# A change to a kernel

A Trainium2 kernel in raw Bass. Each change is traced through the code before it is run; then its result is given, and at the end why.

## The inputs

From the reference program:

~~~python
kernel_name = 'mk_xattn_ffn_d2_seqx_r4_8812b3'
~~~

The reference program's inputs, by name, type and shape:

~~~text
x: float32 [4, 512, 512]
ctx_1024: float32 [4, 512, 256]
L0_xattn_in_proj_w: float32 [512, 256]
L0_xattn_conv_w: float32 [512, 4]
L0_xattn_conv_b: float32 [512]
L0_xattn_x_proj_w: float32 [48, 512]
L0_xattn_dt_proj_w: float32 [512, 16]
L0_xattn_dt_proj_b: float32 [512]
L0_xattn_A_log: float32 [512, 16]
L0_xattn_D: float32 [512]
L0_ffn_router_w: float32 [512, 8]
L0_ffn_gate_w: float32 [8, 512, 512]
L0_ffn_up_w: float32 [8, 512, 512]
L0_ffn_down_w: float32 [8, 512, 512]
L0_ffn_shared_gate_w: float32 [512, 512]
L0_ffn_shared_up_w: float32 [512, 512]
L0_ffn_shared_down_w: float32 [512, 512]
L1_xattn_in_proj_w: float32 [512, 256]
L1_xattn_conv_w: float32 [512, 1, 4]
L1_xattn_conv_b: float32 [512]
L1_xattn_x_proj_w: float32 [48, 512]
L1_xattn_dt_proj_w: float32 [512, 16]
L1_xattn_dt_proj_b: float32 [512]
L1_xattn_A_log: float32 [512, 16]
L1_xattn_D: float32 [512]
L1_ffn_gate_w: float32 [8, 512]
L1_ffn_shared_gate_w: float32 [1, 512]
L1_ffn_shared_gate_up_w: float32 [2816, 512]
L1_ffn_shared_down_w: float32 [512, 1408]
L1_ffn_w13: float32 [8, 704, 512]
L1_ffn_w2: float32 [8, 512, 352]
~~~

## The kernel

This version passes the check below. Parts that the changes do not touch are left out, as marked.

~~~python
from contextlib import ExitStack
import concourse.bass as bass
from concourse import mybir
F32 = mybir.dt.float32
I32 = mybir.dt.int32
U32 = mybir.dt.uint32
ALU = mybir.AluOpType
ACT = mybir.ActivationFunctionType
AX = mybir.AxisListType.X
P = 128
B, L, D = 4, 512, 512
T = B * L // P
NJ = D // P
DC = 256 // P
NS, NR, NTAP = 16, 16, 4
E = 8
DK = D // P
FS = 1408
SUB, FSUB = 4, FS // 4
NCHUNK = FS // P
class Moe:
    def __init__(self, k):
        self.k = k
        self.F = (512, 352)[k]
        self.choices = (1, 2)[k]
        self.chunks = [(f, min(P, self.F - f)) for f in range(0, self.F, P)]
        self.tiles = self.choices * T + E - 1
        self.tiles += self.tiles % 2
        self.sets = (1, 2)[k]
        self.NL = (E, E + 1)[k]
def at_least(eng, sem, n):
    if not (isinstance(n, int) and n <= 0):
        eng.wait_ge(sem, n)
def in_pairs(eng, n, body):
    body(0, 0)
    body(1, 1)
    with eng.Fori(1, n // 2 - 1) as i:
        body(i * 2, 0)
        body(i * 2 + 1, 1)
    body(n - 2, 0)
    body(n - 1, 1)
# ... lines 42 to 46 left out
class Chain:
    def __init__(self, eng, sem, per=0, turn=0, base=0):
        self.eng, self.sem, self.n, self.turn, self.per, self.base = eng, sem, 0, turn, per, base
# ... lines 50 to 55 left out
def program(nc, x, ctxT, mix, moe0, moe1, out):
    ctx = ExitStack()
    with ctx:
        def sb(name, shape, dt=F32):
            return ctx.enter_context(nc.sbuf_tensor(name, shape, dt))
        held = []
        def sem(name):
            held.append(nc.alloc_semaphore(name=name))
            return held[-1]
        def clear_semaphores():
            nc.all_engine_barrier()
            nc.clear_and_free_semaphores(held)
            nc.all_engine_barrier()
            held.clear()
        def dram(name, shape, dt=F32):
            return nc.dram_tensor(name, shape, dt, kind="Internal").ap()
        X = sb("X", [P, T, D])
        Y = sb("Y", [P, T, L])
        big = sb("big", [P, DK * 2 * FS + NCHUNK * D])
# ... lines 75 to 79 left out
        W = sb("W", [P, 12 * 512])
# ... lines 81 to 85 left out
        zb = [W[:, 512 * i:512 * (i + 1)] for i in range(2)]
        zth = [W[:, 1024 + 512 * i:1024 + 512 * (i + 1)] for i in range(2)]
        vb = [W[:, 2048 + 512 * i:2048 + 512 * (i + 1)] for i in range(4)]
        dtwT = sb("dtwT", [P, D])
        xds = sb("xds", [P, B, L])
        cw = sb("cw", [P, NJ, NTAP])
        cbias = sb("cbias", [P, NJ])
# ... lines 93 to 99 stand in the diff
        du = [wk(2), wk(3)]
        dBu = [wk(4), wk(5)]
# ... lines 102 to 108 stand in the diff
        zero = wk(0)
        slot = sb("slot", [P, 2, T], I32)
        wgt = sb("wgt", [P, 3, T])
        eid = sb("eid", [1, 40], I32)
        bank = [ctx.enter_context(nc.psum_tensor(f"bank{i}", [P, 512], F32)) for i in range(8)]
        bc_d = dram("bc_d", [2 * B, 32, L])
        sh_d = dram("sh_d", [T, P, D])
        moes = [Moe(0), Moe(1)]
# ... lines 117 to 119 left out
        def stage_setup():
            s_x, s_z, s_c, s_zero = sem("x_in"), sem("const_set"), sem("const_done"), sem("zeroed")
            with nc.Block() as block:
                @block.sync
                def _(sp):
                    sp.dma_start(X[:, :, :], x.rearrange("(t p) d -> p t d", p=P)).then_inc(s_x, 16)
                    sp.wait_ge(s_z, 2)
                    for k in range(2):
                        n = moes[k].tiles
                        sp.dma_start(xs_d[k].rearrange("(t p) d -> p t d", p=P),
                                     zero.unsqueeze(1).broadcast_to([P, n, D])).then_inc(s_zero, 16)
                    sp.wait_ge(s_x, 16)
                    sp.wait_ge(s_zero, 32)
                @block.gpsimd
                def _(pool):
                    nc.gpsimd.memset(ident[:, :], 0.0).then_inc(s_z, 1)
# ... lines 136 to 141 stand in the diff
                    pool.wait_ge(s_c, 1)
        def stage_proj(k):
            m = mix[k]
            n = f"p{k}_"
            w_in, ctx_in = sem(n + "weights_in"), sem(n + "ctx_in")
            xp_done, xpad_done, conv_done = sem(n + "xp_done"), sem(n + "xpad_done"), sem(n + "conv_done")
            th_done, u_done, xd_done, xds_done = sem(n + "th_done"), sem(n + "u_done"), sem(n + "xd_done"), sem(n + "xds_done")
            bc_out, chain, expa, pad0 = sem(n + "bc_out"), sem(n + "chain"), sem(n + "exp_a"), sem(n + "pad0")
            XP, XD = [bank[0], bank[1]], bank[2]
            with nc.Block() as block:
                @block.sync
                def _(sp):
                    sp.dma_start(winT, m["in_proj"].rearrange("(c p) e -> p c e", p=P)).then_inc(w_in, 16)
                    sp.dma_start(cx, ctxT.rearrange("b (c p) l -> p b c l", p=P)).then_inc(ctx_in, 16)
                    sp.dma_start(xprT, m["x_proj"].rearrange("(j p) r -> p j r", p=P)).then_inc(w_in, 16)
                    sp.wait_ge(pad0, 4)
                    sp.dma_start(dtwT[0:NR, :], m["dt_proj"]).then_inc(w_in, 16)
                    sp.dma_start(cw[:, :, :], m["conv_w"].rearrange("(j p) w -> p j w", p=P)).then_inc(w_in, 16)
# ... lines 160 to 168 left out
                def _(pe):
# ... lines 170 to 177 left out
                    def batch(b):
                        for j in range(NJ):
                            at_least(pe, xpad_done, b * NJ + j - 1)
                            for c in range(DC):
                                last = nc.tensor.matmul(XP[j % 2][:, :], winT[:, c, j * P:(j + 1) * P], cx[:, b, c, :],
# ... lines 183 to 189 left out
                def _(pool):
                    nc.gpsimd.memset(dtwT[:, :], 0.0).then_inc(pad0, 1)
                    nc.gpsimd.memset(xds[:, :, :], 0.0).then_inc(pad0, 1)
# ... lines 193 to 212 left out
                def _(dve):
# ... lines 214 to 222 left out
                    def batch(b):
# ... lines 224 to 228 left out
                        for j in range(NJ):
# ... lines 230 to 233 left out
                            for w in range(1, NTAP):
                                ins = nc.vector.scalar_tensor_tensor(cv[j % 2], xpad[j % 2][:, w:w + L], cw[:, j, w:w + 1],
# ... lines 236 to 238 left out
                            ins.then_inc(conv_done, 1)
# ... lines 240 to 244 left out
        def scan_stage(k, side, pair):
            n = f"s{k}_"
            B_in, C_in = [sem(n + f"B_in{c}") for c in range(4)], [sem(n + f"C_in{c}") for c in range(4)]
            dt_done, pre_read, t_done, sp_l = sem(n + "dt_done"), sem(n + "dt_read"), sem(n + "exp_done"), sem(n + "log_done")
            poly_done, delta_done, du_done = sem(n + "poly_done"), sem(n + "delta_done"), sem(n + "du_done")
            dA_done, dBu_done, scan_done, hC_done = sem(n + "dA_done"), sem(n + "dBu_done"), sem(n + "scan_done"), sem(n + "hC_done")
            sum_done, y_done, picked, tmp_done = sem(n + "sum_done"), sem(n + "y_done"), sem(n + "picked"), sem(n + "tmp_done")
            H, YS = bank[0:4], bank[4]
# ... lines 253 to 258 stand in the diff
                    if ring[(v - d) % sums] == ring[v]:
                        return d
            def nxt(b, j):
                if isinstance(b, int) and b * NJ + j == B * NJ - 1:
                    return None
                return (b, j + 1) if j < NJ - 1 else (b + 1, 0)
            def loads(sp):
                def chunk(b, c):
                    src = bc_d[b + k * B]
                    sp.dma_start(Bb[:, 4 * c:4 * c + 4, :], src[4 * c:4 * c + 4, :].partition_broadcast(P)).then_inc(B_in[c], 16)
                    sp.dma_start(Cb[:, 4 * c:4 * c + 4, :], src[NS + 4 * c:NS + 4 * c + 4, :].partition_broadcast(P)).then_inc(C_in[c], 16)
# ... lines 270 to 314 left out
            def scalar(act):
# ... lines 316 to 335 left out
                def batch(b):
                    for j in range(NJ):
                        for i in range(NS):
# ... lines 339 to 342 left out
                            nc.scalar.activation(H[i % 4][:, :], delta[j % 2], ACT.Exp,
                                                 scale=An[:, j, i:i + 1]).then_inc(dA_done, 1)
                            if y_at + 3 <= i <= y_at + 5 and nxt(b, j):
                                prep(*nxt(b, j), i - y_at - 3)
                            side.step("act", act, b, j * NS + i)
                in_batches(act, batch)
                side.after("act", act)
            def pool_du(pool, b, j):
                g = b * NJ + j
                pool.wait_ge(delta_done, g + 1)
                nc.gpsimd.tensor_tensor(du[j % 2], delta[j % 2], Y[:, g, :], ALU.mult).then_inc(du_done, 1)
            def gpsimd(pool):
                pool_du(pool, 0, 0)
                def batch(b):
                    for j in range(NJ):
                        for i in range(NS):
                            s = b * 64 + j * 16 + i
                            if j == 0 and i % 4 == 0:
# ... lines 361 to 366 stand in the diff
                                pool_du(pool, *nxt(b, j))
                            side.step("pool", pool, b, j * NS + i)
                in_batches(pool, batch)
                side.after("pool", pool)
            def dve_poly(dve, b, j):
                dve.wait_ge(sp_l, b * NJ + j + 1)
                nc.vector.scalar_tensor_tensor(poly, poly, 13.0 / 16.0, expo, ALU.add, ALU.mult).then_inc(poly_done, 1)
            def dve_pick(j):
                nc.vector.copy_predicated(logp, du[j % 2].bitcast(U32), poly).then_inc(picked, 1)
            def dve_delta(dve, b, j):
                dve.wait_ge(picked, b * NJ + j + 1)
                nc.vector.tensor_tensor(delta[j % 2], logp, delta[j % 2], ALU.add).then_inc(delta_done, 1)
            def dve_hC(dve, b, j, i):
# ... lines 380 to 384 left out
                if i % per == 0:
                    at_least(dve, sum_done, g * sums + v - before(v) + 1)
                    nc.vector.tensor_tensor(hC[ring[v]], H[i % 4][:, :], Cb[:, i, :], ALU.mult).then_inc(hC_done, 1)
                else:
                    at_least(dve, hC_done, s - 1)
                    nc.vector.tensor_tensor(hC[2], H[i % 4][:, :], Cb[:, i, :], ALU.mult).then_inc(tmp_done, 1)
                    dve.wait_ge(tmp_done, g * sums + v + 1)
                    dve.wait_ge(hC_done, s)
                    nc.vector.tensor_tensor(hC[ring[v]], hC[ring[v]], hC[2], ALU.add).then_inc(hC_done, 1)
            def dve_y(dve, b, j):
                g = b * NJ + j
                dve.wait_ge(sum_done, (g + 1) * sums)
                nc.vector.scalar_tensor_tensor(Y[:, g, :], Y[:, g, :], dsk[:, j:j + 1], YS[:, :],
                                               ALU.mult, ALU.add).then_inc(y_done, 1)
            def vector(dve):
                dve_poly(dve, 0, 0)
                dve.wait_ge(poly_done, 1)
                dve_pick(0)
                dve_delta(dve, 0, 0)
                def batch(b):
                    for j in range(NJ):
                        for i in range(NS):
# ... lines 407 to 412 stand in the diff
                            dve.wait_ge(dBu_done, s + 1)
                            nc.vector.tensor_tensor_scan(H[i % 4][:, :], H[i % 4][:, :], dBu[i % 2], 0.0,
                                                         ALU.mult, ALU.add).then_inc(scan_done, 1)
                            if i:
                                dve_hC(dve, b, j, i - 1)
                            elif not start:
                                dve_hC(dve, *last_group, NS - 1)
                            if i == y_at and not (isinstance(b, int) and b * NJ + j == 0):
# ... lines 421 to 438 left out
        def stage_stats(name):
            chain, ve, sd, rs = sem(name + "chain"), sem(name + "var_eps"), sem(name + "sqrt"), sem(name + "rstd")
# ... lines 441 to 453 left out
                def _(act):
                    act.wait_ge(ve, 1)
                    nc.scalar.activation(rstdx[:, :, 0], rstd[:, :, 0], ACT.Sqrt).then_inc(sd, 1)
        def stage_gate(k):
            n = f"g{k}_"
            z_done, th_done, g_done, v_done = sem(n + "z_done"), sem(n + "th_done"), sem(n + "g_done"), sem(n + "v_done")
            tr_done, x_done = sem(n + "tr_done"), sem(n + "x_done")
            with nc.Block() as block:
# ... lines 462 to 482 left out
                def _(act):
                    def batch(b):
                        for j in range(NJ):
                            t = b * NJ + j
                            act.wait_ge(z_done, t + 1)
                            at_least(act, g_done, t - 1)
                            nc.scalar.activation(zth[j % 2], zb[j % 2], ACT.Tanh).then_inc(th_done, 1)
                    in_batches(act, batch)
                @block.tensor
                def _(pe):
                    def batch(b):
                        pe.wait_ge(v_done, (b + 1) * NJ)
                        for i in range(NJ):
                            t = b * NJ + i
                            at_least(pe, x_done, t - 1)
                            for j in range(NJ):
                                last = nc.tensor.transpose(bank[i % 2][:, j * P:(j + 1) * P], vb[j][:, i * P:(i + 1) * P], ident[:, :])
                            last.then_inc(tr_done, 1)
                    in_batches(pe, batch)
        xn = [wk(0), wk(1)]
        xT = [wk(2), wk(3)]
# ... lines 504 to 511 stand in the diff
            if k == 0:
                return [W[:, 2048 * i:2048 * (i + 1)].rearrange("p (c f) -> p c f", c=DK) for i in range(3)]
            R = W if q == 0 else Y[:, :, :].rearrange("p t l -> p (t l)")
            gu = R[:, 0:DK * 2 * F].rearrange("p (c f) -> p c f", c=DK)
            dn = R[:, DK * 2 * F:DK * 2 * F + 3 * D].rearrange("p (c n) -> p c n", c=3)
            return [gu[:, :, 0:F], gu[:, :, F:2 * F], dn]
        def expert_sems(n):
            names = ("xn_done xtr_done xT_done g_done u_done s_done h_done htr_done hT_done d_done yo_done "
                     "y_out lg_done lg_read chain").split()
            return {a: sem(n + a) for a in names}
        def pe_transpose_x(pe, S, t, q, xn_step=1):
            pe.wait_ge(S["xn_done"], (t + 1) * xn_step) if xn_step == 1 else pe.wait_ge(S["xn_in"][q], (t - q) * 8 + 16)
            at_least(pe, S["xT_done"], t)
            for c in range(DK):
                last = nc.tensor.transpose(TX[:, c * P:(c + 1) * P], xn[q][:, c * P:(c + 1) * P], ident[:, :])
            last.then_inc(S["xtr_done"], 1)
        def pe_logits(pe, S, t, q, NL):
            at_least(pe, S["lg_read"], t)
            for c in range(DK):
                last = nc.tensor.matmul(LGB[:, 0:NL], xT[q][:, c * P:(c + 1) * P], rw[:, c * NL:(c + 1) * NL],
                                        start=c == 0, stop=c == DK - 1)
            last.then_inc(S["lg_done"], 1)
        def act_copy_xT(act, S, t, q):
            act.wait_ge(S["xtr_done"], t + 1)
            at_least(act, S["u_done"], t - 1)
            nc.scalar.copy(xT[q], TX[:, :]).then_inc(S["xT_done"], 1)
        def act_tanh(act, S, t, q, F):
            act.wait_ge(S["g_done"], t + 1)
            at_least(act, S["htr_done"], t - 1)
            nc.scalar.activation(sg[q][:, 0:F], G_[q][:, 0:F], ACT.Tanh, scale=0.5).then_inc(S["s_done"], 1)
        def dve_h(dve, S, t, q, F):
            dve.wait_ge(S["s_done"], t + 1)
            nc.vector.scalar_tensor_tensor(sg[q][:, 0:F], sg[q][:, 0:F], 1.0, G_[q][:, 0:F], ALU.add,
                                           ALU.mult).then_inc(S["chain"], 1)
            dve.wait_ge(S["chain"], t + 1)
            dve.wait_ge(S["u_done"], t + 1)
            nc.vector.scalar_tensor_tensor(sg[q][:, 0:F], sg[q][:, 0:F], 0.5, U_[q][:, 0:F], ALU.mult,
                                           ALU.mult).then_inc(S["h_done"], 1)
        def pe_gate_up(pe, S, t, q, w, F):
            pe.wait_ge(S["xT_done"], t + 1)
            at_least(pe, S["h_done"], t - 1)
            for dst, wm, done in ((G_[q], w[0], "g_done"), (U_[q], w[1], "u_done")):
                if "w_in" in S:
                    pe.wait_ge(*S["w_in"](t, q, done))
                for c in range(DK):
                    last = nc.tensor.matmul(dst[:, 0:F], xT[q][:, c * P:(c + 1) * P], wm[:, c, :],
                                            start=c == 0, stop=c == DK - 1)
                last.then_inc(S[done], 1)
        def pe_down(pe, S, t, q, w, chunks):
            pe.wait_ge(S["h_done"], t + 1)
            at_least(pe, S["hT_done"], t)
            for c, (f0, fn) in enumerate(chunks):
                last = nc.tensor.transpose(TH[0:fn, c * P:(c + 1) * P], sg[q][:, f0:f0 + fn], ident[:, :])
# ... lines 565 to 569 left out
            for c, (f0, fn) in enumerate(chunks):
                last = nc.tensor.matmul(YD[:, :], hT[q][0:fn, c * P:(c + 1) * P], w[2][0:fn, c, :],
                                        start=c == 0, stop=c == len(chunks) - 1)
            last.then_inc(S["d_done"], 1)
        def act_copy_hT(act, S, t, q, chunks):
            act.wait_ge(S["htr_done"], t + 1)
# ... lines 576 to 578 left out
            ins = nc.scalar.copy(hT[q][:, 0:n], TH[:, 0:n])
            if len(full) < len(chunks):
                fn = chunks[-1][1]
                ins.then_inc(S["hT_part"], 1)
                ins = nc.scalar.copy(hT[q][0:fn, n:n + P], TH[0:fn, n:n + P])
                act.wait_ge(S["hT_part"], t + 1)
            ins.then_inc(S["hT_done"], 1)
        def act_copy_y(act, S, t, q):
            act.wait_ge(S["d_done"], t + 1)
            at_least(act, S["y_out"][q], (t - q) * 8)
            nc.scalar.copy(yo[q], YD[:, :]).then_inc(S["yo_done"], 1)
        def is_last(t, n):
# ... lines 591 to 661 stand in the diff
            w_in = sem("f1_weights_in")
            NL = E + 1
            yf = Y[:, :, :].rearrange("p t l -> p (t l)")
            hF = [yf[:, FS * q:FS * (q + 1)] for q in range(2)]
            hFT = [yf[:, FS * (2 + q):FS * (3 + q)] for q in range(2)]
            parts = [(0, 4), (4, 4), (8, 3)]
            with nc.Block() as block:
                @block.sync
                def _(sp):
                    sp.dma_start(rw[:, 0:DK * NL].rearrange("p (c e) -> p c e", c=DK), w["router"].rearrange("(c p) e -> p c e", p=P)).then_inc(w_in, 16)
                    sp.dma_start(sgu, w["shared_gate_up"].rearrange("(c p) f -> p c f", p=P)).then_inc(w_in, 16)
                    sp.dma_start(sdw, w["shared_down"].rearrange("(c p) n -> p c n", p=P)).then_inc(w_in, 16)
                    def body(t, q):
                        sp.wait_ge(S["yo_done"], t + 1)
                        sp.dma_start(sh_d[t], yo[q]).then_inc(S["y_out"][q], 16)
# ... lines 677 to 680 left out
                def _(dve):
                    def norm(t, q):
                        at_least(dve, S["xtr_done"], t - 1)
                        nc.vector.tensor_scalar(xn[q], X[:, t, :], mv[:, t, 0:1], rstd[:, t, 0:1],
                                                ALU.subtract, ALU.mult).then_inc(S["xn_done"], 1)
                    def body(t, q):
# ... lines 687 to 701 left out
                        nc.vector.tensor_copy(lg[:, t, 0:NL], LGB[:, 0:NL]).then_inc(S["lg_read"], 1)
# ... lines 703 to 705 left out
                    def copy_xT(t, q):
                        act.wait_ge(S["xtr_done"], t + 1)
                        at_least(act, S["lg_done"], t - 1)
                        nc.scalar.copy(xT[q], TX[:, :]).then_inc(S["xT_done"], 1)
# ... lines 710 to 772 left out
        def stage_route(k):
            M = moes[k]
# ... lines 775 to 809 left out
                def _(pe):
                    pe.wait_ge(io, 5)
                    pe.wait_ge(pfx, 1)
                    nc.tensor.matmul(bank[0][:, 0:TE], below, ohs, start=True, stop=True)
                    nc.tensor.matmul(bank[1][:, 0:TE], ones, ohs, start=True, stop=True).then_inc(pfx, 1)
                @block.scalar
                def _(act):
                    act.wait_ge(ex, 1)
                    nc.scalar.activation(exb, exb, ACT.Exp).then_inc(ex, 1)
# ... lines 819 to 890 left out
            xn_done, sc_out, ex, ex2 = sem(n + "xn_done"), [sem(n + f"scattered{q}") for q in range(2)], sem(n + "exp"), sem(n + "sig")
# ... lines 892 to 895 left out
                    def body(t, q):
                        at_least(dve, sc_out[q], (t - q) * 8 * NC)
                        nc.vector.tensor_scalar(xn[q], X[:, t, :], mv[:, t, 0:1], scale[:, t, 0:1],
                                                ALU.subtract, ALU.mult).then_inc(xn_done, 1)
# ... lines 900 to 908 left out
                    def _(act):
                        nc.scalar.activation(wgt[:, 2, :], lg[:, :, E], ACT.Exp, scale=-1.0).then_inc(ex, 1)
# ... lines 911 to 921 left out
        def stage_experts(k, w):
            M = moes[k]
            N, F, chunks, NB = M.tiles, M.F, M.chunks, M.sets
            S = expert_sems(f"e{k}_")
            S["y_out"] = [sem(f"e{k}_y_out{q}") for q in range(2)]
# ... lines 927 to 938 left out
            with nc.Block() as block:
# ... lines 940 to 947 left out
                        sp.dma_start(WS[q][0], w["gate"][e].rearrange("(c p) f -> p c f", p=P)).then_inc(wsem["g"][q % NB], 16)
# ... lines 949 to 961 left out
                def _(pool):
                    def body(t, q):
                        pool.wait_ge(S["yo_done"], t + 1)
                        pool.dma_start(ys_v[t], yo[q]).then_inc(S["y_out"][q], 16)
                    in_pairs(pool, N, body)
                    for q in range(2):
                        pool.wait_ge(S["y_out"][q], 8 * N)
                @block.vector
                def _(dve):
                    in_pairs(dve, N, lambda t, q: dve_h(dve, S, t, q, F))
                @block.scalar
                def _(act):
                    def body(t, q):
# ... lines 975 to 987 left out
                def _(pe):
                    def body(t, q):
# ... lines 990 to 993 left out
                        pe_gate_up(pe, S, t, q, WS[q], F)
                        if not is_first(t):
                            pe_down(pe, S, t - 1, 1 - q, WS[1 - q], chunks)
                        if is_last(t, N):
                            pe_down(pe, S, t, q, WS[q], chunks)
                    in_pairs(pe, N, body)
        class Nothing:
            def before(self, name, eng):
# ... lines 1002 to 1009 stand in the diff
                self.per = self.N // B
                assert self.per * B == self.N and self.per % 2 == 0
                names = "xT_done xtr_done g_done s_done h1_done u_done h_done htr_done hT_done d_done yo_done y_out g_in u_in d_in"
                self.S = {a: sem(f"e{k}_" + a) for a in names.split()}
                self.x_in = [sem(f"e{k}_x_in{q}") for q in range(2)]
                self.xs = xs_d[k].rearrange("(t p) d -> t p d", p=P)
# ... lines 1016 to 1020 left out
            def step(self, name, eng, b, n):
                steps = NJ * NS
                for p in range(n * self.per * self.PIECES // steps, (n + 1) * self.per * self.PIECES // steps):
                    f = p // self.PIECES
                    {"sp": self.sync, "pe": self.tensor, "act": self.scalar, "dve": self.vector,
                     "pool": self.nothing}[name](eng, b * self.per + f, f % 2, p % self.PIECES)
            def nothing(self, eng, t, q, m):
                pass
            def before(self, name, eng):
# ... lines 1030 to 1038 left out
            def after(self, name, eng):
                for t in (self.N, self.N + 1):
                    for m in range(self.PIECES):
                        {"sp": self.sync, "pe": self.tensor, "act": self.scalar, "dve": self.vector,
                         "pool": self.nothing}[name](eng, t, t % 2, m)
                if name == "sp":
                    eng.wait_ge(self.S["y_out"], 16 * self.N)
# ... lines 1046 to 1053 left out
            def sync(self, sp, t, q, m):
                S, N = self.S, self.N
# ... lines 1056 to 1073 left out
            def tensor(self, pe, t, q, m):
                S, N = self.S, self.N
# ... lines 1076 to 1108 left out
            def copy_xT(self, act, t, q):
                act.wait_ge(self.S["xtr_done"], t + 1)
                at_least(act, self.S["u_done"], t - 1)
                nc.scalar.copy(self.xT[q], self.TB[:, :]).then_inc(self.S["xT_done"], 1)
            def scalar(self, act, t, q, m):
                S, N = self.S, self.N
# ... lines 1115 to 1128 left out
            def vector(self, dve, t, q, m):
                S, N = self.S, self.N
                if m == 9 and self.has(t, 0, N):
                    dve.wait_ge(S["s_done"], t + 1)
                    nc.vector.scalar_tensor_tensor(self.sg, self.sg, 1.0, self.G[:, :], ALU.add, ALU.mult).then_inc(S["h1_done"], 1)
# ... lines 1134 to 1136 left out
                    nc.vector.scalar_tensor_tensor(self.sg, self.sg, 0.5, self.U[:, :], ALU.mult, ALU.mult).then_inc(S["h_done"], 1)
        def stage_combine(k):
# ... lines 1139 to 1142 left out
            x_done, ch, o_out = sem(n + "x_done"), sem(n + "chain"), sem(n + "out")
            buf = [[W[:, 512 * (3 * q + i):512 * (3 * q + i + 1)] for i in range(3)] for q in range(2)]
            o_v = out.rearrange("(t p) d -> t p d", p=P)
            with nc.Block() as block:
# ... lines 1147 to 1159 left out
                def _(pool):
                    for t in range(T):
                        at_least(pool, x_done, t - 1)
                        for c in range(NC):
                            nc.gpsimd.indirect_dma_start(
                                out=buf[t % 2][1 + c], out_offset=None, in_=ys_d[k][:, :],
                                in_offset=bass.IndirectOffsetOnAxis(ap=slot[:, c, t:t + 1].bitcast(U32), axis=0)).then_inc(ga_in[t % 2], 16)
                @block.vector
                def _(dve):
                    link = Chain(dve, ch)
                    for t in range(T):
# ... lines 1171 to 1173 left out
                        if k == 0:
                            link(nc.vector.tensor_tensor(xt, xt, buf[q][0], ALU.add))
                            dve.wait_ge(ga_in[q], (t // 2 + 1) * 16)
                            nc.vector.tensor_tensor(xt, xt, buf[q][1], ALU.add).then_inc(x_done, 1)
                        else:
                            link(nc.vector.scalar_tensor_tensor(xt, buf[q][0], wgt[:, 2, t:t + 1], xt, ALU.mult, ALU.add))
                            dve.wait_ge(ga_in[q], (t // 2 + 1) * 32)
                            link(nc.vector.scalar_tensor_tensor(xt, buf[q][1], wgt[:, 0, t:t + 1], xt, ALU.mult, ALU.add))
# ... lines 1182 to 1192 stand in the diff
        stage_proj(1)
        scan_stage(1, Experts(0, moe0), pair=True)
        clear_semaphores()
        stage_combine(0)
        stage_stats("m1_")
        stage_gate(1)
        stage_stats("n1_")
        stage_shared1(moe1)
        clear_semaphores()
# ... lines 1202 to 1205 left out
        clear_semaphores()
def kernel(**inputs):
# ... lines 1208 to 1235 left out
    moe0 = {
# ... lines 1237 to 1242 left out
    F = w13.shape[2] // 2
# ... lines 1244 to 1254 left out
~~~

## The check

Each version is built for the chip and then run in the instruction-level simulator with its race detector on. The run must end, and the outputs must be finite and agree with the reference within bounds. A version can fail by a data race, a semaphore race, a deadlock, NaN or inf, wrong values, a read of memory that it has not written, or a refusal by the build. The simulator fills memory that was never written with NaN and refuses most reads of bytes that still belong to an earlier tile. The race detector takes semaphore waits and drains, with what follows from them, as order. Queue order serves between TensorE's matmuls and transposes, except in the row-tile case below; on another engine it does not order a compute instruction's write after an earlier compute instruction's read, whatever the distance. It also counts as data races, when nothing orders them, two engines on one PSUM bank and 32-partition quadrant, reads included; two matmuls from different row tiles of one tiling mode into one bank and quadrant; and two Pool instructions in which different Q7 cores both read or both write the same 16 partitions, the cores being counted from each operand's start partition. A wait on an engine's compute instruction covers its earlier compute instructions. Most reads of SBUF or PSUM bytes last written under another tensor's name are refused, padding included.

## Change 1, to the kernel above

~~~diff
--- before.py
+++ after.py
@@ -93,7 +93,7 @@
         dtb = sb("dtb", [P, NJ])
         dsk = sb("dsk", [P, NJ])
         An = sb("An", [P, NJ, NS])
-        work = sb("work", [P, 19 * 512])
+        work = sb("work", [P, 20 * 512])
         def wk(i):
             return work[:, 512 * i:512 * (i + 1)]
         delta = [wk(0), wk(1)]
@@ -102,7 +102,10 @@
         hC = [wk(6 + i) for i in range(3)]
         expo, logp, poly = wk(9), wk(10), wk(11)
         mv = sb("mv", [P, T, 2])
-        bst = wk(0)[:, 0:12].rearrange("p (q s) -> p q s", q=2)
+        bst = sb("bst", [P, 2, 6])
+        mvr = sb("mvr", [P, NJ, 2])
+        ve = sb("ve", [P, NJ])
+        powers = sb("powers", [P, 2])
         rstd = sb("rstd", [P, T, 1])
         rstdx = sb("rstdx", [P, T, 1])
         ident = sb("ident", [P, P])
@@ -136,6 +139,8 @@
                     nc.gpsimd.memset(zero, 0.0).then_inc(s_z, 1)
                     nc.gpsimd.memset(pbias[:, 0:1], -0.75 * 3.0 ** -0.5)
                     nc.gpsimd.memset(pbias[:, 1:2], 2.0 ** -7)
+                    nc.gpsimd.memset(powers[:, 0:1], 1e-5)
+                    nc.gpsimd.memset(powers[:, 1:2], -0.5)
                     pool.wait_ge(s_z, 2)
                     nc.gpsimd.affine_select(out=ident[:, :], in_=ident[:, :], compare_op=ALU.not_equal, fill=1.0,
                                             base=0, pattern=[[-1, P]], channel_multiplier=1).then_inc(s_c, 1)
@@ -253,6 +258,7 @@
             per = 2 if pair else 1
             sums = NS // per
             y_at = 2 if pair else 1
+            side.y_done = y_done
             ring = [i % 2 for i in range(sums)] if pair else [i % 3 for i in range(NS - 1)] + [1]
             def before(v):
                 for d in range(1, sums + 1):
@@ -361,6 +367,7 @@
                                 pool.wait_ge(B_in[i // 4], (b + 1) * 16)
                             if i == 0:
                                 pool.wait_ge(du_done, b * NJ + j + 1)
+                            side.ahead("pool", pool, b, j * NS + i)
                             at_least(pool, scan_done, s - 1)
                             nc.gpsimd.tensor_tensor(dBu[i % 2], du[j % 2], Bb[:, i, :], ALU.mult).then_inc(dBu_done, 1)
                             if nxt(b, j) and i == 14:
@@ -407,6 +414,7 @@
                             s = b * 64 + j * 16 + i
                             start = isinstance(b, int) and s == 0
                             last_group = (b, j - 1) if j else (b - 1, NJ - 1)
+                            side.ahead("dve", dve, b, j * NS + i)
                             if i == 11 and nxt(b, j):
                                 dve.wait_ge(poly_done, b * NJ + j + 2)
                             dve.wait_ge(dA_done, s + 1)
@@ -504,8 +512,8 @@
         sg = [wk(4), wk(5)]
         hT = [wk(6), wk(7)]
         yo = [wk(8), xds[:, 0, :]]
-        lg = xds[:, 1, 0:T * (E + 1)].rearrange("p (t e) -> p t e", t=T)
-        rw = xds[:, 1, T * (E + 1):(T + DK) * (E + 1)]
+        lg = sb("lg", [P, T, E + 1])
+        rw = sb("rw", [P, DK * (E + 1)])
         G_, U_, TX, TH, YD, LGB = [bank[0], bank[2]], [bank[1], bank[3]], bank[4], bank[5], bank[6], bank[7]
         def wset(k, q):
             F = moes[k].F
@@ -591,71 +599,6 @@
             return isinstance(t, int) and t == n - 1
         def is_first(t):
             return isinstance(t, int) and t == 0
-        def stage_shared0(w):
-            S = expert_sems("f0_")
-            S["y_out"] = [sem(f"f0_y_out{q}") for q in range(2)]
-            w_in = sem("f0_weights_in")
-            W0 = wset(0, 0)
-            F, chunks, NL = 512, moes[0].chunks, E
-            with nc.Block() as block:
-                @block.sync
-                def _(sp):
-                    sp.dma_start(rw[:, 0:DK * NL].rearrange("p (c e) -> p c e", c=DK), w["router"].rearrange("(c p) e -> p c e", p=P)).then_inc(w_in, 16)
-                    for i, name in enumerate(("shared_gate", "shared_up", "shared_down")):
-                        sp.dma_start(W0[i], w[name].rearrange("(c p) f -> p c f", p=P)).then_inc(w_in, 16)
-                    def body(t, q):
-                        sp.wait_ge(S["yo_done"], t + 1)
-                        sp.dma_start(sh_d[t], yo[q]).then_inc(S["y_out"][q], 16)
-                    in_pairs(sp, T, body)
-                    for q in range(2):
-                        sp.wait_ge(S["y_out"][q], 8 * T)
-                @block.vector
-                def _(dve):
-                    def norm(t, q):
-                        at_least(dve, S["xtr_done"], t - 1)
-                        nc.vector.tensor_scalar(xn[q], X[:, t, :], mv[:, t, 0:1], rstd[:, t, 0:1],
-                                                ALU.subtract, ALU.mult).then_inc(S["xn_done"], 1)
-                    def body(t, q):
-                        if is_first(t):
-                            norm(0, 0)
-                            norm(1, 1)
-                        if not (isinstance(t, int) and t >= T - 2):
-                            norm(t + 2, q)
-                        dve.wait_ge(S["lg_done"], t + 1)
-                        nc.vector.tensor_copy(lg[:, t, 0:NL], LGB[:, 0:NL]).then_inc(S["lg_read"], 1)
-                        dve_h(dve, S, t, q, F)
-                    in_pairs(dve, T, body)
-                @block.scalar
-                def _(act):
-                    def body(t, q):
-                        if is_first(t):
-                            act_copy_xT(act, S, 0, 0)
-                        if not is_last(t, T):
-                            act_copy_xT(act, S, t + 1, 1 - q)
-                        act_tanh(act, S, t, q, F)
-                        if not is_first(t):
-                            act_copy_hT(act, S, t - 1, 1 - q, chunks)
-                            act_copy_y(act, S, t - 1, 1 - q)
-                        if is_last(t, T):
-                            act_copy_hT(act, S, t, q, chunks)
-                            act_copy_y(act, S, t, q)
-                    in_pairs(act, T, body)
-                @block.tensor
-                def _(pe):
-                    pe.wait_ge(w_in, 64)
-                    def body(t, q):
-                        if is_first(t):
-                            pe_transpose_x(pe, S, 0, 0)
-                        if not is_last(t, T):
-                            pe_transpose_x(pe, S, t + 1, 1 - q)
-                        pe.wait_ge(S["xT_done"], t + 1)
-                        pe_logits(pe, S, t, q, NL)
-                        pe_gate_up(pe, S, t, q, W0, F)
-                        if not is_first(t):
-                            pe_down(pe, S, t - 1, 1 - q, W0, chunks)
-                        if is_last(t, T):
-                            pe_down(pe, S, t, q, W0, chunks)
-                    in_pairs(pe, T, body)
         def stage_shared1(w):
             S = expert_sems("f1_")
             S["y_out"] = [sem(f"f1_y_out{q}") for q in range(2)]
@@ -1002,8 +945,245 @@
                 pass
             def step(self, name, eng, b, n):
                 pass
-            after = before
-        class Experts:
+            ahead, after = step, before
+        class Shared(Nothing):
+            START, FRAME, PIECES = 15, 14, 64
+            ADD, ROUND = (8, 9, 11, 12), (7, 8, 10, 11)
+            def __init__(self, w):
+                self.w = w
+                made_by = {"dve": "z_done zg_done v_done x_done st_done mv_done xn_done h1_done h_done lg_read",
+                           "act": "zt_done xT_done s_done hT_done yo_done",
+                           "pe": "vtr_done xtr_done g_done u_done lg_done htr_done d_done",
+                           "pool": "ve_done rstd_done", "sp": "y_out"}
+                self.made_by = {e: v.split() for e, v in made_by.items()}
+                self.S = {a: sem("sh_" + a) for v in self.made_by.values() for a in v}
+                self.w_in = sem("sh_weights_in")
+                self.W0 = wset(0, 0)
+                self.G, self.U, self.TB = bank[5], bank[6], bank[7]
+                self.xn, self.xT, self.sg, self.hT = wk(12), [wk(13), wk(14)], wk(15), wk(16)
+                self.zth, self.yo = self.xn, self.sg
+                self.v = [wk(17), wk(18), wk(19), big[:, 2 * NS * L:2 * NS * L + 512]]
+            def past(self, eng, name, n):
+                eng.wait_ge(self.S[name], n + 1)
+            def before(self, name, eng):
+                for a in self.made_by[name]:
+                    eng.sem_inc(self.S[a], 1)
+                if name == "sp":
+                    eng.dma_start(rw[:, 0:DK * E].rearrange("p (c e) -> p c e", c=DK),
+                                  self.w["router"].rearrange("(c p) e -> p c e", p=P)).then_inc(self.w_in, 16)
+                    for i, m in enumerate(("shared_gate", "shared_up", "shared_down")):
+                        eng.dma_start(self.W0[i], self.w[m].rearrange("(c p) f -> p c f", p=P)).then_inc(self.w_in, 16)
+            def pieces(self, n):
+                span = NJ * NS - self.START
+                k = n - self.START
+                return [divmod(p, self.FRAME) for p in range(k * self.PIECES // span, (k + 1) * self.PIECES // span)] if k >= 0 else []
+            def step(self, name, eng, b, n):
+                last = isinstance(b, int) and b == B
+                if not last or n < NS:
+                    self.gate(name, eng, b, *divmod(n, NS))
+                if isinstance(b, int) and b == 0:
+                    return
+                t0 = b * NJ - NJ
+                run = {"sp": self.sync, "pe": self.tensor, "act": self.scalar, "dve": self.vector, "pool": self.gpsimd}[name]
+                run(eng, b, t0, n, [])
+                run(eng, b, t0, None, self.pieces(n))
+            def ahead(self, name, eng, b, n):
+                if isinstance(b, int) and b == 0:
+                    return
+                t0 = b * NJ - NJ
+                at = self.pieces(n)
+                if name == "dve":
+                    if n == self.ADD[0] + 1:
+                        self.past(eng, "x_done", t0 + 1)
+                    if n == self.ADD[0] + 2:
+                        self.past(eng, "st_done", t0 + 1)
+                    for r, m in at:
+                        if m == 2 and r < NJ - 1:
+                            self.past(eng, "st_done", t0 + r + 2)
+                        if m == 1 and r:
+                            self.past(eng, "lg_done", t0 + r)
+                if name == "pool":
+                    if n == self.ADD[0] + 4:
+                        self.past(eng, "ve_done", t0 + 1)
+                    for r, m in at:
+                        if m == 4 and r < NJ - 1:
+                            self.past(eng, "ve_done", t0 + r + 2)
+            def after(self, name, eng):
+                for n in range(NJ * NS):
+                    self.ahead(name, eng, B, n)
+                    self.step(name, eng, B, n)
+                if name == "sp":
+                    self.past(eng, "y_out", 16 * T)
+            def gate(self, name, eng, b, j, i):
+                first = isinstance(b, int) and b == 0
+                if first and j == 0:
+                    return
+                g, v = b * NJ + (j - 1), self.v[(j - 1) % NJ]
+                i -= 3 if j else 0
+                if name == "dve" and i == 2:
+                    self.past(eng, "vtr_done", b * NJ if j else b * NJ - NJ)
+                    nc.vector.tensor_scalar(v, X[:, g, :], mv[:, g, 0:1], rstdx[:, g, 0:1],
+                                            ALU.subtract, ALU.mult).then_inc(self.S["z_done"], 1)
+                if name == "act" and i == 5:
+                    self.past(eng, "z_done", g + 1)
+                    self.past(eng, "zg_done", g)
+                    if not first:
+                        self.past(eng, "xtr_done", b * NJ - NJ + (j + 1 if j else 0))
+                    nc.scalar.activation(self.zth, v, ACT.Tanh).then_inc(self.S["zt_done"], 1)
+                if name == "dve" and i == 5:
+                    self.past(eng, "zt_done", g + 1)
+                    nc.vector.scalar_tensor_tensor(v, self.zth, 1.0, v, ALU.add, ALU.mult).then_inc(self.S["zg_done"], 1)
+                if name == "dve" and i == 6:
+                    eng.wait_ge(self.y_done, g + 1)
+                    self.past(eng, "zg_done", g + 1)
+                    nc.vector.tensor_tensor(v, v, Y[:, g, :], ALU.mult).then_inc(self.S["v_done"], 1)
+            def bn(self, r, X_t):
+                nc.vector.bn_stats(bst[:, r % 2, :], X_t).then_inc(self.S["st_done"], 1)
+            def vector(self, dve, b, t0, n, at):
+                S, past = self.S, self.past
+                banks = [self.G, self.U, self.TB, self.G]
+                for r in range(NJ):
+                    if n == self.ADD[r]:
+                        past(dve, "vtr_done", t0 + r + 1)
+                        nc.vector.tensor_tensor(X[:, t0 + r, :], X[:, t0 + r, :], banks[r][:, :], ALU.add).then_inc(S["x_done"], 1)
+                if n == self.ADD[0] + 1:
+                    self.bn(0, X[:, t0, :])
+                if n == self.ADD[0] + 2:
+                    nc.vector.bn_aggr(mvr[:, 0, :], bst[:, 0, :]).then_inc(S["mv_done"], 1)
+                if n == self.ADD[0] + 5:
+                    self.norm(dve, b, t0, 0)
+                for r, m in at:
+                    if r < NJ - 1:
+                        if m == 0:
+                            self.bn(r + 1, X[:, t0 + (r + 1), :])
+                        if m == 2:
+                            nc.vector.bn_aggr(mvr[:, r + 1, :], bst[:, (r + 1) % 2, :]).then_inc(S["mv_done"], 1)
+                        if m == 5:
+                            self.norm(dve, b, t0, r + 1)
+                    if r < NJ:
+                        if m == 9:
+                            past(dve, "s_done", t0 + r + 1)
+                            nc.vector.scalar_tensor_tensor(self.sg, self.sg, 1.0, self.G[:, :], ALU.add, ALU.mult).then_inc(S["h1_done"], 1)
+                        if m == 11:
+                            past(dve, "h1_done", t0 + r + 1)
+                            past(dve, "u_done", t0 + r + 1)
+                            nc.vector.scalar_tensor_tensor(self.sg, self.sg, 0.5, self.U[:, :], ALU.mult, ALU.mult).then_inc(S["h_done"], 1)
+                    if m == 1 and r:
+                        nc.vector.tensor_copy(lg[:, t0 + (r - 1), 0:E], self.G[:, 0:E]).then_inc(S["lg_read"], 1)
+            def norm(self, dve, b, t0, r):
+                self.past(dve, "rstd_done", t0 + r + 1)
+                self.past(dve, "zg_done", b * NJ + max(r - 1, 0))
+                nc.vector.tensor_scalar(self.xn, X[:, t0 + r, :], mvr[:, r, 0:1], rstd[:, t0 + r, 0:1],
+                                        ALU.subtract, ALU.mult).then_inc(self.S["xn_done"], 1)
+            def gpsimd(self, pool, b, t0, n, at):
+                def root(r, second):
+                    if not second:
+                        self.past(pool, "mv_done", t0 + r + 1)
+                        nc.gpsimd.tensor_tensor(ve[:, r:r + 1], mvr[:, r, 1:2], powers[:, 0:1], ALU.add).then_inc(self.S["ve_done"], 1)
+                    else:
+                        nc.gpsimd.tensor_copy(mv[:, t0 + r, 0:1], mvr[:, r, 0:1])
+                        nc.gpsimd.tensor_tensor(rstd[:, t0 + r, 0:1], ve[:, r:r + 1], powers[:, 1:2], ALU.pow).then_inc(self.S["rstd_done"], 1)
+                if n in (self.ADD[0] + 3, self.ADD[0] + 4):
+                    root(0, n == self.ADD[0] + 4)
+                for r, m in at:
+                    if r < NJ - 1 and m in (2, 4):
+                        root(r + 1, m == 4)
+            def transpose(self, dst, src, done):
+                for c in range(DK):
+                    last = nc.tensor.transpose(dst[:, c * P:(c + 1) * P], src[:, c * P:(c + 1) * P], ident[:, :])
+                last.then_inc(self.S[done], 1)
+            def product(self, dst, at, w, c, done):
+                ins = nc.tensor.matmul(dst[:, :], at[:, c * P:(c + 1) * P], w[:, c, :], start=c == 0, stop=c == DK - 1)
+                if c == DK - 1:
+                    ins.then_inc(self.S[done], 1)
+            def tensor(self, pe, b, t0, n, at):
+                S, past = self.S, self.past
+                for r, (dst, free, count) in enumerate(((self.G, "lg_read", 0), (self.U, "hT_done", 0),
+                                                        (self.TB, "yo_done", 0), (self.G, "x_done", 1))):
+                    if n == self.ROUND[r]:
+                        if r == 0:
+                            past(pe, "v_done", b * NJ)
+                        past(pe, free, t0 + count)
+                        for j in range(NJ):
+                            last = nc.tensor.transpose(dst[:, j * P:(j + 1) * P], self.v[j][:, r * P:(r + 1) * P], ident[:, :])
+                        last.then_inc(S["vtr_done"], 1)
+                if n == self.START - 1:
+                    past(pe, "xn_done", t0 + 1)
+                    past(pe, "x_done", t0 + NJ)
+                    self.transpose(self.TB, self.xn, "xtr_done")
+                for r, m in at:
+                    if m == 0 and r:
+                        past(pe, "h_done", t0 + r)
+                        self.transpose(self.U, self.sg, "htr_done")
+                    if r < NJ:
+                        if m == 1:
+                            pe.wait_ge(self.w_in, 64)
+                            past(pe, "xT_done", t0 + r + 1)
+                        if m == 1 and r:
+                            past(pe, "lg_read", t0 + r)
+                        if 1 <= m <= 4:
+                            self.product(self.G, self.xT[r % 2], self.W0[0], m - 1, "g_done")
+                        if m == 6 and r:
+                            past(pe, "hT_done", t0 + r)
+                        if 6 <= m <= 9:
+                            self.product(self.U, self.xT[r % 2], self.W0[1], m - 6, "u_done")
+                        if m == 11:
+                            past(pe, "h1_done", t0 + r + 1)
+                            for c in range(DK):
+                                last = nc.tensor.matmul(self.G[:, 0:E], self.xT[r % 2][:, c * P:(c + 1) * P],
+                                                        rw[:, c * E:(c + 1) * E], start=c == 0, stop=c == DK - 1)
+                            last.then_inc(S["lg_done"], 1)
+                    if m == 6 and r < NJ - 1:
+                        past(pe, "xn_done", t0 + r + 2)
+                        if r > 1:
+                            past(pe, "yo_done", t0 + r - 1)
+                        self.transpose(self.TB, self.xn, "xtr_done")
+                    d0 = 10 if r < NJ else 4
+                    if d0 <= m < d0 + DK and r:
+                        if m == d0:
+                            past(pe, "hT_done", t0 + r)
+                            past(pe, "xT_done", t0 + min(r + 2, NJ))
+                            past(pe, "yo_done", t0 + r - 1)
+                        self.product(self.TB, self.hT, self.W0[2], m - d0, "d_done")
+            def scalar(self, act, b, t0, n, at):
+                S, past = self.S, self.past
+                def copy_xT(r):
+                    past(act, "xtr_done", t0 + r + 1)
+                    past(act, "lg_done", t0 + max(r - 1, 0))
+                    nc.scalar.copy(self.xT[r % 2], self.TB[:, :]).then_inc(S["xT_done"], 1)
+                def copy_y(r):
+                    past(act, "d_done", t0 + r + 1)
+                    past(act, "htr_done", t0 + min(r + 2, NJ))
+                    nc.scalar.copy(self.yo, self.TB[:, :]).then_inc(S["yo_done"], 1)
+                if n == self.START + 1:
+                    copy_xT(0)
+                for r, m in at:
+                    if m == 3 and 2 <= r < NJ:
+                        copy_y(r - 2)
+                    if (m == 5 if r < NJ else m == 2) and r:
+                        past(act, "htr_done", t0 + r)
+                        past(act, "d_done", t0 + r - 1)
+                        nc.scalar.copy(self.hT, self.U[:, :]).then_inc(S["hT_done"], 1)
+                    if m == 8 and r < NJ:
+                        past(act, "g_done", t0 + r + 1)
+                        past(act, "htr_done", t0 + r)
+                        act.wait_ge(S["y_out"], (t0 + max(r - 1, 0)) * 16 + 1)
+                        nc.scalar.activation(self.sg, self.G[:, :], ACT.Tanh, scale=0.5).then_inc(S["s_done"], 1)
+                    if m == 10 and r < NJ - 1:
+                        copy_xT(r + 1)
+                    if r == NJ and m == 2:
+                        act.wait_ge(S["y_out"], (t0 + NJ - 2) * 16 + 1)
+                    if r == NJ and m == 1:
+                        copy_y(NJ - 2)
+                    if r == NJ and m == 7:
+                        act.wait_ge(S["y_out"], (t0 + NJ - 1) * 16 + 1)
+                        copy_y(NJ - 1)
+            def sync(self, sp, b, t0, n, at):
+                for r, m in at:
+                    for tile in ([r - 2] if m == 5 and 2 <= r else []) + ([NJ - 1] if r == NJ and m == 7 else []):
+                        self.past(sp, "yo_done", t0 + tile + 1)
+                        sp.dma_start(sh_d[t0 + tile], self.yo).then_inc(self.S["y_out"], 16)
+        class Experts(Nothing):
             PIECES = 14
             def __init__(self, k, w):
                 self.k, self.w, self.N = k, w, moes[k].tiles
@@ -1182,11 +1362,10 @@
                             nc.vector.scalar_tensor_tensor(xt, buf[q][2], wgt[:, 1, t:t + 1], xt, ALU.mult, ALU.add).then_inc(x_done, 1)
         stage_setup()
         stage_proj(0)
-        scan_stage(0, Nothing(), pair=False)
         stage_stats("m0_")
-        stage_gate(0)
-        stage_stats("n0_")
-        stage_shared0(moe0)
+        clear_semaphores()
+        scan_stage(0, Shared(moe0), pair=False)
+        clear_semaphores()
         stage_route(0)
         stage_scatter(0)
         clear_semaphores()
~~~

### Trace

1. Hunks in order.
 - `work` grows from 19 to 20 slots of 512.
 - `bst` leaves `wk(0)`; `mvr`, `ve` and `powers` are new tensors.
 - Two Pool memsets fill `powers`.
 - `side.y_done = y_done`, plus `side.ahead` on Pool and DVE.
 - `lg` and `rw` leave `xds`.
 - `stage_shared0` goes.
 - `class Shared` arrives: banks 5-7, `wk(12)`..`wk(19)`, the tail of `big`, `W`, and semaphores `sh_*`.
 - `Experts` derives from `Nothing`.
 - The main sequence puts `m0_` stats before the scan and drops `stage_gate(0)`, `n0_` and `stage_shared0`.

2. Space. X 32768, Y 32768, big 67584, W 24576, dtwT 2048, xds 8192, cw/cbias/dtb/dsk 112, An 256 and work 40960 make 209264 bytes. mv 128, bst/mvr/ve/powers 104, rstd and rstdx 128, ident 512, slot 128, wgt 192, eid 160, lg 576 and rw 144 bring it to 211336. `pbias` adds 8 at least. The usable size is about 212992. The printed sum fits, though other allocations may stand in left-out lines. The `big` tail is 16384..16896 and `big` holds 4*2816+5632 = 16896, so `self.v[3]` ends exactly at the edge.

3. New operands. `powers` is written by two memsets in setup, and Pool's later `wait_ge(s_c, 1)` covers them. `lg[:, t, 0:E]` is written from `self.G` by DVE, `rw` by the DMA on `w_in`. Pool reads only SBUF (`mvr`, `ve`, `powers`), never PSUM. The Trainium skill does not say whether Pool takes `pow`; nothing printed refutes it.

4. Semaphore base. `before` adds 1 to each semaphore and `past(n)` waits for n+1. The calls of `before` are in left-out lines; one per engine is assumed.

5. Is the shared buffer `wk(15)` (`sg` and `yo`) safe? tanh of r at m=8 waits `y_out >= (t0+max(r-1,0))*16+1`. For r=3 this is tiles through t0+1 stored, the last store issued at r=3, m=5. At r=4, m=1 `copy_y(2)` waits `htr_done` t0+4. At m=7 the store of tile 2 is waited on before `copy_y(3)`. Only one store is in flight at a time, so the multiples of 16 are sound.

6. Gate rotation. For b=1, j=0, DVE forms z for g=3 at n=2, act does tanh at n=5, and v follows at n=6 after `y_done` 4. PE round 0 at n=7 waits `v_done` 4. `v[0]` is rewritten at j=1, n=21 behind `vtr_done` b*NJ. The adds at 8, 9, 11, 12 follow `vtr_done`. `bn(1)` reads X tile t0+1, added at n=9 just before `bn(0)`; the `st_done` wait at n=10 covers that add. These close.

7. `xn` and `zth` are both `wk(12)`. Who orders norm(r+1)'s write after PE's transpose of norm(r)? The pieces: `PIECES`=64, span=49. norm(0) is at n=13, its transpose at n=14. norm(1) is piece 5, k=4, n=19. norm(2) is piece 19, k=15, n=30. norm(3) is piece 33, k=26, n=41. `norm` itself waits only `rstd_done` and `zg_done`; it has no wait on `xtr_done`.

8. Middle batch, b=2, t0=4. Act at n=16 runs `copy_xT(0)`, which waits `xtr_done` past 5. Act's next `dA_done` comes behind that wait, and DVE at n=17 waits on that `dA_done`. So norm(1) at n=19 is ordered after the transpose. norm(2) waits `zg_done` past b*NJ+1 = 9. That gate's tanh (n=24) waited `xtr_done` past t0+2 = 6, so norm(2) is ordered too. norm(3) is ordered the same way through the gate at n=40 and `xtr_done` past 7. Inside the loop the buffer is protected by the scan's traffic and the gates.

9. The tail, `after`, with b=B=4, t0=12. There is no scan here, hence no `dA_done` wait between n=16 and n=19. Act and PE go through `ahead` and `step` only. DVE from norm(0) on:
 - `norm(0)` at n=13, then `bn(1)` at n=15.
 - `past(st_done, 14)`, its own semaphore.
 - `bn_aggr`, incrementing `mv_done`.
 - `norm(1)` waiting `rstd_done` past 14 and `zg_done` past 16.

 Pool's side of `rstd_done` waits `mv_done` and `ve_done`, made by DVE and Pool. `zg_done` past 16 was reached at n=5. None of these descends from PE's transpose at n=14.

10. Could an earlier DVE wait cover it? The last PE wait is `vtr_done` t0+4 = 16 at n=12, for round 3. The transpose of `xn` follows that round, waiting `xn_done` 13 and `x_done` 16, so an earlier PE completion does not include it. Its own increment, `xtr_done`, is awaited only by act's `copy_xT(0)`, and DVE first consumes act's progress at m=9 (`s_done`), four pieces after norm(1). PE's read of `wk(12)` for tile 12 and DVE's write of tile 13 are unordered. The queues are different engines, so queue order gives nothing.

11. Further on in the tail: norm(2) waits `past("zg_done", 16+1)`, value 18. `zg_done` receives 1 from `before`, 3 gates in b=0, 4 in each of b=1..3, and 1 in the tail because `if not last or n < NS` admits j=0 only: 17 in all. The wait for 18 is never met, so DVE would stop at norm(2). This is a certain hang, but it stands after norm(1) and its unordered write.

12. Remaining: `self.TB` reuse between `d_done` and `xtr_done` goes through `yo_done` and `xT_done`; `mv` written by Pool follows `mv_done`, hence follows DVE's gate reads. `clear_semaphores` stands between barriers.

13. Weighing: two faults, both on every schedule and both in the tail of the first scan. The unordered overwrite of `wk(12)` at norm(1) is met before norm(2)'s unreachable wait. A detector that reports on access should name the race; if it reports only afterwards, the hang shows instead. The forecast is a data race on `xn`, with deadlock as the close second.

Verdict before the run: it fails with a data race (chance of passing: 3 in 100).

### Result

The version deadlocked.

~~~text
DeadlockException: Deadlock detected!
simulate(): machine quiescent with 44 timeline(s) still parked — deadlock:
  core 0 I-2028: parked on SemWait { wait: SyncWait { sync_type: semaphore, id: 100, ant_name: Some("sh_z_done"), wait_mode: sem_ge_imm, wait_value: Some(2), wait_reg: None }, receive_overhead_ns: 4 }
  core 0 I-2936: parked on SemWait { wait: SyncWait { sync_type: semaphore, id: 143, ant_name: Some("s0_scan_done"), wait_mode: sem_ge_imm, wait_value: Some(26), wait_reg: None }, receive_overhead_ns: 35 }
  core 0 I-3755: parked on SemWait { wait: SyncWait { sync_type: semaphore, id: 110, ant_name: Some("sh_zt_done"), wait_mode: sem_ge_imm, wait_value: Some(2), wait_reg: None }, receive_overhead_ns: 7 }
  core 0 I-703: parked on SemWait { wait: SyncWait { sync_type: semaphore, id: 142, ant_name: Some("s0_dBu_done"), wait_mode: sem_ge_imm, wait_value: Some(52), wait_reg: None }, receive_overhead_ns: 0 }
[cut]
~~~

## Trying a fix

The cut message parks a wait for `sh_z_done` 2, act's at gate g=0 (n=24), and one for `sh_zt_done` 2, DVE's at the same n. `s0_scan_done` 26 is Pool's wait for s=27: 25 scans ran. DVE's z at n=21 precedes its parked wait, so its increment landed, yet `sh_z_done` is below 2. The base 1 from `before("dve", ...)` is missing. Printed `vector` and `gpsimd` open without a `before` call, so step 4's assumption fails; Pool's base is likely missing too. `Shared` must set each engine's base once, whichever left-out hooks exist; its `step` at b=0, n=0 reaches every engine before any use. Steps 7 to 11 name two tail faults hidden behind this: norm(1) lacks `xtr_done`, and norm(2) and norm(3) ask for gates that the tail never runs.

~~~diff
--- before.py
+++ after.py
@@ -959,4 +959,5 @@
                 self.S = {a: sem("sh_" + a) for v in self.made_by.values() for a in v}
                 self.w_in = sem("sh_weights_in")
+                self.begun = set()
                 self.W0 = wset(0, 0)
                 self.G, self.U, self.TB = bank[5], bank[6], bank[7]
@@ -967,4 +968,7 @@
                 eng.wait_ge(self.S[name], n + 1)
             def before(self, name, eng):
+                if name in self.begun:
+                    return
+                self.begun.add(name)
                 for a in self.made_by[name]:
                     eng.sem_inc(self.S[a], 1)
@@ -979,4 +983,6 @@
                 return [divmod(p, self.FRAME) for p in range(k * self.PIECES // span, (k + 1) * self.PIECES // span)] if k >= 0 else []
             def step(self, name, eng, b, n):
+                if isinstance(b, int) and b == 0 and n == 0:
+                    self.before(name, eng)
                 last = isinstance(b, int) and b == B
                 if not last or n < NS:
@@ -1073,5 +1079,7 @@
             def norm(self, dve, b, t0, r):
                 self.past(dve, "rstd_done", t0 + r + 1)
-                self.past(dve, "zg_done", b * NJ + max(r - 1, 0))
+                tail = isinstance(b, int) and b == B
+                self.past(dve, "zg_done", b * NJ + (0 if tail else max(r - 1, 0)))
+                self.past(dve, "xtr_done", t0 + r)
                 nc.vector.tensor_scalar(self.xn, X[:, t0 + r, :], mvr[:, r, 0:1], rstd[:, t0 + r, 0:1],
                                         ALU.subtract, ALU.mult).then_inc(self.S["xn_done"], 1)
~~~

Each engine now adds its base exactly once, before the first gate at n=16, so z reaches 2 at n=21. In the tail `zg_done` is asked for 17, which it has, and `xtr_done` orders norm after the previous transpose; that transpose depends only on the norm before it, so no cycle arises. No space is added. The risk lies in faults not yet reached in the rest of the pipeline, and in left-out `step` calls. Chance of passing: 72 in 100.

The patched version passed the check.

The pass confirms that the hang is gone and that the start of `step` is reached on the engines that had no base. Which engines already called `before` stands in left-out lines; PE had its base in the failing run, since DVE's wait for `vtr_done` at n=21 passed before any round. The patch cures the fault and keeps the change; which hunk was needed for the tail was not tested alone, and nothing was run on a chip. Inside the loop the `xtr_done` wait repeats order that step 8 found. The forecast's "depends only on the norm before it" is false: `norm(0)`'s transpose also waits `x_done`, and that of tile 3 waits `yo_done`.

## Why change 1 failed

The deciding rule is arithmetic in the code: `past` waits for `n + 1`, so each semaphore in `made_by` needs a base of 1, which `before` adds on the producer's engine, and a wait value that the increments cannot reach never passes. Before the change `Nothing` stood here, with no such semaphores. The same missing increments would leave a chip hung, so it is harmed too.

The tail adds two more rules. A gate count must be one that the tail still makes. And a wait on one's own `zg_done` orders `norm` after a transpose where a wait for `xtr_done` stands ahead of that gate's tanh on act; the tail runs no such gate after `norm(0)`, so norm(1) needs another order there, which the patch gives with its own wait for `xtr_done`.

The trace in hindsight. Step 4 went wrong: "The calls of `before` are in left-out lines; one per engine is assumed." For Pool and DVE the starts of `gpsimd` and `vector` are printed and hold no call. Counting `z_done` for g=0 (1 reached, 2 wanted) would have shown the hang at n=24 of b=0. Step 6 closed the gate without these values.

Steps 9 and 11 inherit the assumption: `zg_done` past 16 needs 17, a total that includes the missing base. With the base restored the count stands, and norm(2)'s wait for 18 cannot be met. Steps 7 to 10 found the missing order on `wk(12)` in the tail, which also stands on the code. Neither fault was reached in the failing run, and no run shows either alone; the patched version mends both. Step 13 counted two faults where there were three, and its ranking was wrong because the stop comes in the first batch, far ahead of the tail.

To carry over. When a change biases its semaphores by a starting increment, find the call that adds it in each producing engine's stream, then compare the first wait's value with the increments made by then.
